# A change to a kernel

A Trainium2 kernel in raw Bass. Each change is traced through the code before it is run; then its result is given, and at the end why.

## The inputs

From the reference program:

~~~python
kernel_name = 'mk_gnn_preln_d4_gnn_r8_e9ac5d'
~~~

The reference program's inputs, by name, type and shape:

~~~text
x: float32 [12500, 64]
src: int32 [212500]
dst: int32 [212500]
edge_attr_16: float32 [212500, 16]
edge_weight: float32 [212500]
L0_gnn_W_l: float32 [64, 64]
L0_gnn_W_r: float32 [64, 64]
L0_gnn_att: float32 [64]
L0_gnn_bias: float32 [64]
L2_gnn_Wq: float32 [144, 64]
L2_gnn_bq: float32 [64]
L2_gnn_W0: float32 [144, 64]
L2_gnn_b0: float32 [64]
L2_gnn_g0: float32 [64]
L2_gnn_beta0: float32 [64]
L2_gnn_W1: float32 [64, 64]
L2_gnn_b1: float32 [64]
L2_gnn_g1: float32 [64]
L2_gnn_beta1: float32 [64]
L2_gnn_Wf: float32 [64, 1]
L2_gnn_bf: float32 [1]
L3_gnn_W_self: float32 [64, 64]
L3_gnn_b_self: float32 [64]
L3_gnn_W_neigh: float32 [64, 64]
L3_gnn_b_neigh: float32 [64]
~~~

## The kernel

This version passes the check below. Parts that the changes do not touch are left out, as marked.

~~~python
from contextlib import ExitStack
from collections import namedtuple
import numpy as np
import concourse.bass as bass
from concourse import mybir
P = 128
D = 64
F32 = mybir.dt.float32
BF16 = mybir.dt.bfloat16
I32 = mybir.dt.int32
U32 = mybir.dt.uint32
U8 = mybir.dt.uint8
# ... lines 13 to 15 left out
ds = bass.ds
EA = 16
G = 4
R = 8
CH = 3
SC = 3
RECD = 2 + EA
RECS = 3
NEG = -(2.0 ** 100)
EPS_NODE = 1e-5
EPS_MLP = 1e-6
DST, SRC = 0, 1
class Sizes:
    def __init__(self, n, e):
# ... lines 30 to 32 left out
        self.NBK = -(-(self.NB + 1) // G) * G
        self.PADKEY = self.NB * P
        self.C = -(-(e + P) // (P * CH * SC * 2)) * (CH * SC * 2)
        self.EP = self.C * P
        self.STEPS = -(-(e // P + self.NB) // (G * R)) * (G * R)
# ... lines 38 to 44 stand in the diff
    return namedtuple("Named", values.keys())(*values.values())
def after(eng, sem, value, alone=False):
    if not (isinstance(value, int) and value <= 0):
        eng.wait_ge(sem, value)
        if alone:
            eng.nop(nofuse=True)
class Links:
    def __init__(self, eng, sem, per):
        self.eng, self.sem, self.per = eng, sem, per
    def run(self, n):
        self.start, self.n = n * self.per, 0
    def __call__(self, ins):
        self.n += 1
        ins.then_inc(self.sem, 1)
        self.eng.wait_ge(self.sem, self.start + self.n)
    def end(self):
        assert self.n == self.per, self.n
# ... lines 62 to 64 left out
    return ap.unsqueeze(2).broadcast_to([P, ap.shape[1], d])
def rows_of(ap, m):
    return ap.unsqueeze(1).broadcast_to([P, m, ap.shape[1]])
class Group:
# ... lines 69 to 80 stand in the diff
        turn(t // R, t % R)
    with eng.Fori(lead, z.NIT) as it:
        for j in range(R):
            turn(it, j)
    for t in range(z.NG, z.NG + lag_max):
        turn(t // R, t % R)
def counted(eng, n, body):
# ... lines 88 to 100 stand in the diff
        (k.beta1[:], io.beta1.partition_broadcast(P)), (k.wf[:], io.Wf.partition_broadcast(P)),
        (k.wfb[:], io.bf.partition_broadcast(P)),
        (k.w3[:, 0, :], io.W_selfT), (k.w3[:, 1, :], io.W_neighT),
        (k.b3[:], io.b_self.partition_broadcast(P)), (k.b3n[:], io.b_neigh.partition_broadcast(P)),
    ]
    s = k.csem
    with nc.Block() as block:
        @block.sync
        def _(sp):
            for out, src in loads:
                sp.dma_start(out, src).then_inc(s.consts, 16)
# ... lines 112 to 119 stand in the diff
            pool.iota(k.iota[:], [[1, P]], base=0, channel_multiplier=0,
                      allow_small_or_imprecise_dtypes=True).then_inc(s.iota, 1)
            pool.iota(k.pidx[:], [[0, 1]], base=0, channel_multiplier=1,
                      allow_small_or_imprecise_dtypes=True).then_inc(s.iota, 1)
        @block.vector
        def _(v):
            link = Links(v, s.clink, 13)
            link.run(0)
            v.memset(k.wqe4[:], 0.0).then_inc(s.wqe_clear, 1)
            v.wait_ge(s.iota, 2)
# ... lines 130 to 139 left out
            v.tensor_scalar(k.w1g[:], k.w1[:], k.g0[:], None, ALU.mult).then_inc(s.weights_scaled, 1)
# ... lines 141 to 154 left out
        def _(pe):
# ... lines 156 to 158 left out
            pe.matmul(k.bank[2][0:D, 0:1], k.centre[:], k.wfcol[:], start=True, stop=True).then_inc(s.products, 1)
def norm_vector(v, k, z, link, s, n):
# ... lines 161 to 165 left out
    v.tensor_scalar(k.nstat[:, 2, :], k.nstat[:, 1, :], 1.0 / D, EPS_NODE, ALU.mult, ALU.add).then_inc(s.nvar_done, 1)
    v.wait_ge(s.nsqrt_done, n + 1)
    link(v.reciprocal(k.nstat[:, 1, :], k.nstat[:, 0, :]))
    link(v.scalar_tensor_tensor(k.hbuf, k.hbuf, 0.0, over_features(k.nstat[:, 1, :]), ALU.max, ALU.mult))
def norm_scalar(a, k, s, n):
    a.wait_ge(s.nvar_done, n + 1)
    a.activation(k.nstat[:, 0, :], k.nstat[:, 2, :], ACT.Sqrt).then_inc(s.nsqrt_done, 1)
def rank_edges(v, k, z, key, n):
    s, cc = k.s1, z.C // CH
    rank_link = s.rank_link[key]
    link = Links(v, rank_link, 13 + (2 if key == DST else 0) + 2 * z.SJ + z.NBUCK + CH * 3 * z.NBUCK)
# ... lines 177 to 180 left out
    first = link.start + link.n
    with v.Fori(0, z.NBUCK) as b:
        v.tensor_scalar(k.same[:], k.hi[:], k.iota[:, ds(b, 1)], None, ALU.is_equal, ALU.add,
                        accum_out=k.cnt[:, ds(b, 1)]).then_inc(rank_link, 1)
        v.wait_ge(rank_link, first + b + 1)
    link.n += z.NBUCK
    v.tensor_copy(k.cnt2[:], k.cnt[:]).then_inc(s.counted, 1)
# ... lines 188 to 203 left out
    last = z.NB - 1
# ... lines 205 to 211 left out
    v.scalar_tensor_tensor(k.off2[:], k.step_no[:], float(P), k.off[:], ALU.mult, ALU.add).then_inc(s.off_sum, 1)
# ... lines 213 to 217 left out
    v.tensor_scalar(k.blk128[:], k.blk[:], float(P), None, ALU.mult).then_inc(s.tables_done, 1)
    for part in range(CH):
        cols = slice(part * cc, (part + 1) * cc)
        at = link.start + link.n
        with v.Fori(0, z.NBUCK) as b:
            v.tensor_scalar(k.same[:, 0:cc], k.hi[:, cols], k.iota[:, ds(b, 1)], None, ALU.is_equal).then_inc(rank_link, 1)
# ... lines 224 to 228 left out
            v.copy_predicated(o.pos_int[:, cols], k.same[:, 0:cc], k.run[:]).then_inc(rank_link, 1)
# ... lines 230 to 233 left out
def sort_and_project(nc, io, z, k):
    s, NG25 = k.s1, z.NBK // G
    units = z.C // SC
    with nc.Block() as block:
        @block.sync
        def _(sp):
            sp.dma_start(k.x[:], io.x.rearrange("(b p) d -> p b d", p=P)).then_inc(s.x_loaded, 16)
            sp.dma_start(k.order[DST].key_int[:], io.dst.rearrange("(p c) -> p c", p=P)).then_inc(s.dst_loaded, 16)
            sp.dma_start(k.order[SRC].key_int[:], io.src.rearrange("(p c) -> p c", p=P)).then_inc(s.src_loaded, 16)
            sp.dma_start(k.w, io.w.rearrange("(p c) -> p c", p=P)).then_inc(s.w_loaded, 16)
            def tables_to_dram(n, key):
# ... lines 245 to 248 left out
                sp.dma_start(k.offs[key], k.off_dram[key].partition_broadcast(1)).then_inc(s.tables_in, 16)
                sp.dma_start(k.blks[key][:, 1:P * z.SJ + 1], k.blk_dram[key].partition_broadcast(1)).then_inc(s.tables_in, 16)
# ... lines 251 to 254 left out
            def load_attr(it, half):
                u = 2 * it + half
                after(sp, s.staged, u - 1)
                sp.dma_start(k.attr_in[:, half], attr[:, ds(u * SC, SC), :]).then_inc(s.attr_loaded[half], 16)
# ... lines 259 to 267 left out
        def _(a):
            norm_scalar(a, k, s, 0)
            a.wait_ge(s.norm_done, 1)
            def project(i):
                a.activation(k.hs[:], k.hbuf[:, ds(i * G, G), :], ACT.Copy).then_inc(s.hs_done, 1)
                a.wait_ge(s.hsT_done, i + 1)
                a.activation(k.hTn[:], k.bank[6][0:D, :], ACT.Copy).then_inc(s.hT_done, 1)
# ... lines 275 to 277 left out
                a.activation(k.tab[:, ds(i * G, G), 0:D], pr[:, :, D:2 * D], ACT.Copy).then_inc(s.xl_done, 1)
            with a.Fori(0, NG25) as i:
                project(i)
            def stage(key, n, it, half):
# ... lines 282 to 286 left out
                if key == DST:
                    a.wait_ge(s.attr_loaded[half], 16 * (it + 1))
# ... lines 289 to 293 left out
                a.activation(k.pos_st[:, half], o.pos_int[:, cols], ACT.Copy).then_inc(s.staged, 1)
# ... lines 295 to 308 left out
        def _(pe):
            def project(i):
# ... lines 311 to 314 left out
                pe.wait_ge(s.hT_done, i + 1)
# ... lines 316 to 321 left out
            def count_sums(n):
                pe.wait_ge(s.counted, n + 1)
                pe.matmul(k.bank[0][:, 0:z.NBUCK], k.before[:], k.cnt2[:], start=True, stop=True)
                pe.matmul(k.bank[1][:, 0:z.NBUCK], k.ones[:], k.cnt2[:], start=True, stop=True).then_inc(s.count_sums, 1)
# ... lines 326 to 329 left out
        def _(v):
# ... lines 331 to 334 left out
            v.tensor_copy(k.pidx2[:], k.pidx[:]).then_inc(s.norm_done, 1)
# ... lines 336 to 348 left out
        def _(pool):
            pool.iota(k.step_no[:], [[1, z.SJ]], base=0, channel_multiplier=z.SJ,
                      allow_small_or_imprecise_dtypes=True).then_inc(s.step_no_done, 1)
            def scatter(key, it, half, n):
                u = 2 * it + half
                dram, width = (k.recd_dram, RECD) if key == DST else (k.recs_dram, RECS)
                after(pool, s.staged, n * units + u + 1, alone=True)
                for c in range(SC):
                    pool.indirect_dma_start(
                        dram, bass.IndirectOffsetOnAxis(ap=k.pos_st[:, half, c:c + 1].bitcast(U32), axis=0),
                        k.rec[:, half, c, 0:width], None).then_inc(s.scattered[half], 16)
            for n, key in ((0, DST), (1, SRC)):
                with pool.Fori(0, units // 2) as it:
                    for half in range(2):
                        scatter(key, it, half, n)
            for half in range(2):
# ... lines 365 to 375 stand in the diff
    sum_p = bank[3][:, 0:G * (D + 1)].rearrange("p (g d) -> p g d", g=G)
    me_p = bank[3][:, 2 * P + 64:2 * P + 64 + G]
    def z_p(two):
        return bank[0][:, 0:G * width] if mlp else bank[0][:, two * G * D:(two + 1) * G * D]
    def loaded(g):
        return 16 * G * g.use
    with nc.Block() as block:
        @block.sync
        def _(sp):
            sp.dma_start(k.b128[:], k.b128_dram[DST].partition_broadcast(P)).then_inc(s.table_in, 16)
            def load_windows(g):
                after(sp, s.s_done, g.c - R + 1)
                for i in range(G):
                    off = sp.value_load(k.offs[DST][0:1, ds(g.n * G + i, 1)], min_val=0, max_val=z.E)
                    sp.dma_start(k.win[:, g.at, i, :], k.recd_dram[ds(off, P), :]).then_inc(s.win_loaded[g.at], 16)
            pipelined(sp, z, layer, [(0, load_windows)])
        @block.gpsimd
        def _(pool):
            def gather(g):
                after(pool, s.s_done, g.c - R + 1, alone=True)
# ... lines 396 to 402 stand in the diff
        @block.scalar
# ... lines 404 to 455 stand in the diff
                after(pe, s.hotT_done, g.c, alone=True)
# ... lines 457 to 508 stand in the diff
            start(v.tensor_scalar(k.fresh[:, 1:z.STEPS], k.fresh[:, 1:z.STEPS], NEG, None, ALU.mult))
            start(v.memset(k.fresh[:, 0:1], NEG))
            start(v.memset(k.peak[:, 0:1], NEG))
            def one_hots(g):
# ... lines 513 to 521 left out
            def logits(g):
                after(v, s.relu_done, g.c + 1)
                v.scalar_tensor_tensor(k.tmp[:], z_p(g.two), 0.2, k.tmp[:], ALU.mult, ALU.add).then_inc(s.lr_done, 1)
                after(v, s.lr_done, g.c + 1)
                t = k.tmp[:].rearrange("p (g d) -> p g d", g=G)
# ... lines 527 to 537 stand in the diff
                link(v.tensor_tensor_scan(now, fresh, k.ms[:, g.two], k.peak[:, ds(g.n * G, 1)], ALU.add, ALU.max))
                link(v.tensor_tensor(k.dp[:], before, fresh, ALU.add))
                v.tensor_tensor(k.dd[:, g.two, 0], k.dp[:], now, ALU.subtract)
# ... lines 541 to 546 stand in the diff
                after(v, s.s_done, g.c + 1)
                v.tensor_tensor(k.ts[:], sum_p, over_features(k.cc[:, g.two, 1], D + 1), ALU.mult).then_inc(s.ts_done, 1)
                b = [v.value_load(k.blks[DST][0:1, ds(g.n * G + i, 1)], min_val=0, max_val=z.NB - 1) for i in range(G + 1)]
                nodes = [k.acc[:, ds(x, 1), :].rearrange("p a d -> p (a d)") for x in b]
                after(v, s.ts_done, g.c + 1)
                for i in range(G):
# ... lines 553 to 574 stand in the diff
            sp.dma_start(k.b128[:], k.b128_dram[SRC].partition_broadcast(P)).then_inc(s.table_in, 16)
            def load_windows(g):
                after(sp, s.w_sum, g.c - R + 1)
                for i in range(G):
                    off = sp.value_load(k.offs[SRC][0:1, ds(g.n * G + i, 1)], min_val=0, max_val=z.E)
                    sp.dma_start(k.win[:, g.at, i, 0:RECS], k.recs_dram[ds(off, P), :]).then_inc(s.win_loaded[g.at], 16)
            pipelined(sp, z, layer, [(0, load_windows)])
        @block.gpsimd
        def _(pool):
            def gather(g):
                after(pool, s.w_sum, g.c - R + 1, alone=True)
                after(pool, s.win_loaded[g.at], loaded(g), alone=True)
                for i in range(G):
# ... lines 588 to 590 left out
                    ).then_inc(s.gathered[g.at], 16)
            pipelined(pool, z, layer, [(0, gather)])
        @block.tensor
        def _(pe):
            def sums(g):
                after(pe, s.w_hot, g.c + 1, alone=True)
# ... lines 597 to 603 stand in the diff
        @block.vector
        def _(v):
            v.wait_ge(s.table_in, 16 * (layer + 1))
            def weigh(g):
                after(v, s.win_loaded[g.at], loaded(g))
                v.tensor_tensor(k.lo[:, g.two], k.win[:, g.at, :, 1], k.b128[:, ds(g.n * G, G)],
                                ALU.subtract).then_inc(s.w_lo, 1)
# ... lines 611 to 617 stand in the diff
                after(v, s.w_sum, g.c + 1)
                for i in range(G):
                    b = v.value_load(k.blks[SRC][0:1, ds(g.n * G + i + 1, 1)], min_val=0, max_val=z.NB - 1)
                    node = k.acc[:, ds(b, 1), 0:D].rearrange("p a d -> p (a d)")
                    v.tensor_tensor(node, node, sum_p(g)[:, i, :], ALU.add).then_inc(s.w_acc1, 1)
# ... lines 623 to 630 stand in the diff
    after(pe, s.h0_done, m + 1, alone=True)
    after(pe, s.hT_done[0], m, alone=True)
# ... lines 633 to 679 stand in the diff
        last = v.scalar_tensor_tensor(k.t1[:, g, :], k.bank[5][:, g * P:g * P + D], k.rstd[:, 0, g:g + 1], k.w1b[:],
                                      ALU.mult, ALU.add)
    last.then_inc(s.t_done, 1)
def mlp_h1(a, k, m):
    s = k.s
    after(a, s.t_done, m + 1)
    after(a, s.hT_p_done[1], m)
    a.activation(k.h1[:], k.t1[:], ACT.Relu).then_inc(s.h1_done, 1)
def mlp_turn1(pe, k, m):
    s = k.s
    after(pe, s.h1_done, m + 1, alone=True)
    after(pe, s.hT_done[1], m, alone=True)
# ... lines 692 to 706 stand in the diff
    last.then_inc(s.second_done, 1)
def second_p(k):
    return k.bank[7][:, 0:G * (D + 1)].rearrange("p (g d) -> p g d", g=G)
# ... lines 710 to 720 stand in the diff
    v.tensor_scalar(out, k.dot[:], k.wfb[:], 0.0, ALU.add, ALU.max).then_inc(s.logit_done, 1)
def close_layer(nc, z, k, layer, table):
    s, n = k.s, layer
    with nc.Block() as block:
        @block.vector
        def _(v):
            link = Links(v, s.close_link[layer], {0: 10, 1: 1, 2: 10}[layer] + 6)
            link.run(0)
            if layer != 1:
                v.memset(k.top[:], NEG).then_inc(s.top_set, 1)
                v.wait_ge(s.top_set, layer // 2 + 1)
                with v.Fori(0, z.NB) as b:
                    at = v.value_load(k.lasts[0:1, ds(b, 1)], min_val=0, max_val=z.STEPS)
                    v.tensor_scalar(k.top[:, ds(b, 1)], k.peak[:, ds(at, 1)], 0.0, None, ALU.add).then_inc(s.top_done, 1)
                v.wait_ge(s.top_done, z.NB * (layer // 2 + 1))
# ... lines 736 to 738 left out
                v.wait_ge(s.self_exp, layer // 2 + 1)
                c0, c1 = k.nstat[:, 0, :], k.nstat[:, 1, :]
                tmp, sums = k.tab[:, :, 0:D], k.acc[:, :, 0:D]
                link(v.tensor_tensor(k.acc[:], k.acc[:], over_features(c0, D + 1), ALU.mult))
                link(v.tensor_tensor(k.acc[:, :, D], k.acc[:, :, D], c1, ALU.add))
                v.wait_ge(s.own_in, 16 * (layer // 2 + 1))
# ... lines 745 to 757 left out
            v.memset(k.acc[:], 0.0).then_inc(s.norm_done, 1)
        @block.scalar
        def _(a):
            if layer != 1:
                a.wait_ge(s.self_diff, layer // 2 + 1)
                a.activation(k.nstat[:, 0:2, :], k.nstat[:, 0:2, :], ACT.Exp).then_inc(s.self_exp, 1)
            norm_scalar(a, k, s, n)
        @block.sync
        def _(sp):
            if layer != 1:
                own = k.xl_dram if layer == 0 else k.q_dram
                sp.dma_start(k.hbuf, own.rearrange("(b p) d -> p b d", p=P)).then_inc(s.own_in, 16)
            if table is not None:
                sp.wait_ge(s.norm_done, n + 1)
                sp.dma_start(table.rearrange("(b p) d -> p b d", p=P), k.hbuf).then_inc(s.h_out, 16)
                sp.wait_ge(s.h_out, 16 if layer == 0 else 32)
def mlp_nodes(nc, z, k):
# ... lines 775 to 781 stand in the diff
        @block.scalar
        def _(a):
            def group(i):
                a.activation(k.hs[:], k.hbuf[:, ds(i * G, G), :], ACT.Copy).then_inc(s.hs_done, 1)
                a.wait_ge(s.hsT_done, i + 1)
                a.activation(k.hTn[:], bank[3][0:D, :], ACT.Copy).then_inc(s.hTn_done, 1)
                a.wait_ge(s.ab_done, i + 1)
                after(a, s.a_out, 16 * i)
# ... lines 790 to 811 stand in the diff
        @block.tensor
        def _(pe):
            def group(i):
                after(pe, s.hs_done, i + 1, alone=True)
# ... lines 816 to 824 left out
                mlp_turn0(pe, k, 0, i)
                mlp_first(pe, k, i)
                mlp_turn1(pe, k, i)
                mlp_second(pe, k, i)
# ... lines 829 to 834 stand in the diff
                v.tensor_tensor(b_st, grouped(1), rows_of(k.bq0[:], G), ALU.add).then_inc(s.b_done, 1)
# ... lines 836 to 844 stand in the diff
    s, groups = k.s, z.NBK // G
    full = z.N // P
    with nc.Block() as block:
        @block.scalar
        def _(a):
            a.wait_ge(s.own_in, 48)
            def group(i):
                for part, src in ((0, k.hbuf), (1, k.acc)):
                    n = 2 * i + part
                    a.activation(k.hs[:], src[:, ds(i * G, G), 0:D], ACT.Copy).then_inc(s.l_hs, 1)
                    a.wait_ge(s.l_hsT, n + 1)
                    a.activation(k.hTn[:], k.bank[6][0:D, :], ACT.Copy).then_inc(s.l_hT, 1)
# ... lines 857 to 859 left out
        def _(pe):
            def group(i):
# ... lines 862 to 875 left out
        def _(v):
            link = Links(v, s.l_link, 2)
            def group(i):
# ... lines 879 to 887 left out
        def _(sp):
            sp.dma_start(k.hbuf, k.h3_dram.rearrange("(b p) d -> p b d", p=P)).then_inc(s.own_in, 16)
            sp.wait_ge(s.l_x, groups)
            sp.dma_start(io.out[0:full * P, :].rearrange("(b p) d -> p b d", p=P), k.x[:, 0:full, :]).then_inc(s.out_done, 16)
            rest = z.N - full * P
            if rest:
                sp.dma_start(io.out[full * P:z.N, :], k.x[0:rest, full, :]).then_inc(s.out_done, 16)
            sp.wait_ge(s.out_done, 32 if rest else 16)
def build(nc, io, n, e):
    z = Sizes(n, e)
# ... lines 898 to 903 stand in the diff
            return out
        def sem(name):
            return top.enter_context(nc.semaphore(name))
        def sb(name, shape, dt=F32, ctx=top):
            return ctx.enter_context(nc.sbuf_tensor(name, shape, dt))
# ... lines 909 to 919 left out
        k.b128_dram = [dram(f"b128{o}_dram", (P * z.SJ,), BF16) for o in "ds"]
        k.x = sb("x", [P, NBK, D])
        k.tab = sb("tab", [P, NBK, 2 * D])
        k.acc = sb("acc", [P, NBK, D + 1])
# ... lines 924 to 933 stand in the diff
        k.peak = sb("peak", [P, z.STEPS + 1])
        k.lasts = sb("lasts", [1, NBUCK], I32)
        k.steps = sb("steps", [4, P * z.SJ + 1], I32)
        k.offs = [k.steps[2 * o:2 * o + 1, 0:P * z.SJ] for o in (DST, SRC)]
        k.blks = [k.steps[2 * o + 1:2 * o + 2, :] for o in (DST, SRC)]
        k.ident = sb("ident", [P, P])
        k.identb = sb("identb", [P, P], BF16)
        k.iota = sb("iota", [P, P])
# ... lines 942 to 946 left out
        k.wqa = sb("wqa", [D, 2 * D])
        k.wqb = sb("wqb", [D, 2 * D])
        k.wqe4 = sb("wqe4", [G * RECD, G, 2 * D])
        k.iotab = sb("iotab", [P, P], BF16)
        k.bq0 = sb("bq0", [P, 2 * D])
# ... lines 952 to 959 left out
        k.bank = [top.enter_context(nc.psum_tensor(f"bank{i}", [P, 512], F32)) for i in range(8)]
        with ExitStack() as early:
# ... lines 962 to 972 left out
            k.before = sb("before", [P, P], ctx=early)
            k.ones = sb("ones", [P, P], ctx=early)
            k.csem = named(**{m: sem(m) for m in ("consts", "iota", "clink", "weights_scaled", "products", "wqe_clear", "wqe_in")})
# ... lines 976 to 978 left out
                pos_int=sb(f"pos_int{o}", [P, C], I32, early)) for o in "ds"]
# ... lines 980 to 982 left out
            k.run = sb("run", [P, C // CH], I32, early)
# ... lines 984 to 995 left out
            k.s1 = named(
                rank_link=[sem("rank_link_dst"), sem("rank_link_src")],
                ranked=[sem("ranked_dst"), sem("ranked_src")], tables_out=[sem("tables_out_dst"), sem("tables_out_src")],
                attr_loaded=[sem("attr_loaded0"), sem("attr_loaded1")], scattered=[sem("scattered0"), sem("scattered1")],
                **{m: sem("first_" + m) for m in (
                    "counted", "count_sums", "off_sum", "tables_done", "tables_in", "x_loaded", "dst_loaded",
                    "src_loaded", "w_loaded", "xl_done", "xl_out", "staged", "norm_done", "hs_done", "hsT_done", "hT_done",
# ... lines 1003 to 1011 stand in the diff
        k.tmp = sb("tmp", [P, G * D])
        k.ms = sb("ms", [P, 2, G])
        k.nme = sb("nme", [P, 2, G])
        k.dp = sb("dp", [P, G])
# ... lines 1016 to 1018 left out
        k.atT = sb("atT", [G * RECD, P])
        k.h0 = sb("h0", [P, 2, G, D])
        k.hT = sb("hT", [D, 2, G * P])
        k.sq = sb("sq", [P, 2, G, D])
# ... lines 1023 to 1041 stand in the diff
        close_layer(nc, z, k, 0, k.h1_dram)
        sum_edges(nc, z, k, 1, k.h1_dram)
        close_layer(nc, z, k, 1, None)
        mlp_nodes(nc, z, k)
# ... lines 1046 to 1049 left out
def kernel(**inputs):
# ... lines 1051 to 1074 left out
    for name, value in laid.items():
        value = _np.ascontiguousarray(value)
# ... lines 1077 to 1079 left out
    tensors["out"] = nc.dram_tensor("out", (n, D), F32, kind="ExternalOutput").ap()
    io = named(**tensors)
# ... lines 1082 to 1084 left out
~~~

## The check

Each version is built for the chip and then run in the instruction-level simulator with its race detector on. The run must end, and the outputs must be finite and agree with the reference within bounds. A version can fail by a data race, a semaphore race, a deadlock, NaN or inf, wrong values, a read of memory that it has not written, or a refusal by the build. The simulator fills memory that was never written with NaN and refuses most reads of bytes that still belong to an earlier tile.

## Change 1, to the kernel above

~~~diff
--- before.py
+++ after.py
@@ -38,7 +38,7 @@
         self.NG = self.STEPS // G
         self.NIT = self.NG // R
         self.SJ = -(-self.STEPS // P)
-        assert self.NIT >= 3 and self.STEPS >= self.C
+        assert self.NIT >= 4 and self.STEPS >= self.C
 class Place:
     pass
 def named(**values):
@@ -69,12 +69,12 @@
     def __init__(self, n, c, at, use):
         self.n, self.c, self.at, self.two, self.use = n, c, at, at % 2, use
 def pipelined(eng, z, layer, stages):
-    lag_max = max(lag for lag, _ in stages)
-    lead = max(-(-lag_max // R), 1)
+    lag_max = max(lag for lag, *_ in stages)
+    lead = 1 + -(-lag_max // R)
     def turn(it, j):
-        for lag, what in stages:
+        for lag, what, *more in stages:
             n = R * it + (j - lag)
-            if isinstance(n, int) and not 0 <= n < z.NG:
+            if isinstance(n, int) and not 0 <= n < z.NG + sum(more):
                 continue
             what(Group(n, (layer // 2) * z.NG + n, (j - lag) % R, layer * z.NIT + it + (j - lag) // R + 1))
     for t in range(lead * R):
@@ -88,13 +88,18 @@
     body(0)
     with eng.Fori(1, n) as i:
         body(i)
+def twice_counted(eng, n, body):
+    body(0)
+    body(1)
+    with eng.Fori(2, n) as i:
+        body(i)
 def load_constants(nc, io, z, k):
     loads = [
         (k.attw[:], io.att.partition_broadcast(P)), (k.bias0[:], io.bias.partition_broadcast(P)),
         (k.wlr[:, 0:D], io.W_l), (k.wlr[:, D:2 * D], io.W_r),
-        (k.wqa[:, 0:D], io.Wq[0:D, :]), (k.wqa[:, D:2 * D], io.W0[0:D, :]),
-        (k.wqb[:, 0:D], io.Wq[D:2 * D, :]), (k.wqb[:, D:2 * D], io.W0[D:2 * D, :]),
-        (k.bq0[:, 0:D], io.bq.partition_broadcast(P)), (k.bq0[:, D:2 * D], io.b0.partition_broadcast(P)),
+        (k.wqa[:, 0:D], io.W0[0:D, :]), (k.wqa[:, D:2 * D], io.Wq[0:D, :]),
+        (k.wqb[:, 0:D], io.W0[D:2 * D, :]), (k.wqb[:, D:2 * D], io.Wq[D:2 * D, :]),
+        (k.bq0[:, 0:D], io.b0.partition_broadcast(P)), (k.bq0[:, D:2 * D], io.bq.partition_broadcast(P)),
         (k.w1[:], io.W1), (k.g0[:], io.g0), (k.beta0[:], io.beta0),
         (k.w1b[:], io.b1.partition_broadcast(P)), (k.g1[:], io.g1.rearrange("(p a) -> p a", a=1)),
         (k.wfcol[:], io.Wf.rearrange("(p a) -> p a", a=1)),
@@ -112,8 +117,8 @@
             sp.wait_ge(s.wqe_clear, 1)
             for g in range(G):
                 at = slice(g * RECD + 2, (g + 1) * RECD)
-                sp.dma_start(k.wqe4[at, g, 0:D], io.Wq[2 * D:2 * D + EA, :]).then_inc(s.wqe_in, 16)
-                sp.dma_start(k.wqe4[at, g, D:2 * D], io.W0[2 * D:2 * D + EA, :]).then_inc(s.wqe_in, 16)
+                sp.dma_start(k.wqe4[at, g, D:2 * D], io.Wq[2 * D:2 * D + EA, :]).then_inc(s.wqe_in, 16)
+                sp.dma_start(k.wqe4[at, g, 0:D], io.W0[2 * D:2 * D + EA, :]).then_inc(s.wqe_in, 16)
             sp.wait_ge(s.wqe_in, 32 * G)
         @block.gpsimd
         def _(pool):
@@ -365,11 +370,10 @@
                 pool.wait_ge(s.scattered[half], 16 * SC * units)
 def softmax_edges(nc, z, k, layer):
     s, bank, mlp = k.s, k.bank, layer == 2
-    first = z.NBK // G
+    first = k.first
     e_done, e0 = (s.logit_done, first) if mlp else (s.e_done, 0)
     table, width = (k.a2_dram, 2 * D) if mlp else (k.xl_dram, D)
-    late = 4 if mlp else 2
-    value = k.val if mlp else k.rows
+    columns = slice(2 * D - width, 2 * D)
     negT_p = bank[1].bitcast(BF16)[:, 0:G * P].rearrange("p (g n) -> p g n", g=G)
     atT_p = bank[1][0:G * RECD, 3 * P:4 * P]
     mx_p = bank[2].rearrange("p (g n) -> p g n", g=G)
@@ -396,7 +400,7 @@
                 after(pool, s.win_loaded[g.at], loaded(g), alone=True)
                 for i in range(G):
                     pool.indirect_dma_start(
-                        k.rows[:, g.at, i, 0:width], None, table,
+                        k.rows[:, g.at, i, columns], None, table,
                         bass.IndirectOffsetOnAxis(ap=k.win[:, g.at, i, 0:1].bitcast(U32), axis=0)
                     ).then_inc(s.gathered[g.at], 16)
             pipelined(pool, z, layer, [(0, gather)])
@@ -404,52 +408,51 @@
         def _(a):
             def mask_logits(g):
                 after(a, e_done, e0 + g.n + 1)
-                after(a, s.ehT_done, g.c - 1)
-                for i in range(G):
-                    last = a.activation(k.eh[:, g.two, i, :], k.neg[:, g.at, i, :], ACT.Identity,
+                after(a, s.ehT_done, g.c - 3)
+                for i in range(G):
+                    last = a.activation(k.eh[:, g.at % 4, i, :], k.neg[:, g.at, i, :], ACT.Identity,
                                         bias=k.e[:, g.at, i:i + 1])
                 last.then_inc(s.eh_done, 1)
             def copy_one_hots(g):
                 after(a, s.negT_done, g.c + 1)
+                after(a, s.me_done, g.c - R + 1)
                 if mlp:
+                    after(a, s.z_done, g.c)
                     a.activation(k.atT[:], atT_p, ACT.Copy)
-                a.activation(k.hotT[:, g.at % 4], negT_p, ACT.Copy, scale=-1.0 / NEG, bias=1.0).then_inc(s.hotT_done, 1)
+                a.activation(k.hotT[:, g.at], negT_p, ACT.Copy, scale=-1.0 / NEG, bias=1.0).then_inc(s.hotT_done, 1)
             def relu(g):
                 after(a, s.z_done, g.c + 1)
                 after(a, s.e_done, g.c)
                 a.activation(k.tmp[:], z_p(g.two), ACT.Relu, scale=0.8).then_inc(s.relu_done, 1)
-            def take_z(g):
-                after(a, s.z_done, g.c + 1)
-                q = z_p(0).rearrange("p (g d) -> p g d", g=G)
-                a.activation(k.val[:, g.at, :, 0:D], q[:, :, 0:D], ACT.Copy)
-                mlp_h0(a, k, q[:, :, D:2 * D], g.two, first + g.n)
             def exp_peaks(g):
                 after(a, s.dd_done, g.c + 1)
+                after(a, s.sum_link, G * (g.c - 1))
                 a.activation(k.cc[:, g.two], k.dd[:, g.two], ACT.Exp).then_inc(s.cc_done, 1)
             def exp_logits(g):
                 after(a, s.nme_done, g.c + 1)
                 after(a, s.s_done, g.c - 1)
                 after(a, s.eh_done, g.c + 1)
                 for i in range(G):
-                    last = a.activation(k.ph[:, g.two, i, :], k.eh[:, g.two, i, :], ACT.Exp,
+                    last = a.activation(k.ph[:, g.two, i, :], k.eh[:, g.at % 4, i, :], ACT.Exp,
                                         bias=k.nme[:, g.two, i:i + 1])
                 last.then_inc(s.ph_done, 1)
             if mlp:
                 pipelined(a, z, layer, [
-                    (2, lambda g: mlp_rstd_guess(a, k, 0, first + g.n)), (late, mask_logits), (3, lambda g: mlp_square1(a, k, first + g.n)),
-                    (1, copy_one_hots), (2, lambda g: mlp_h1(a, k, first + g.n)), (1, take_z), (2, lambda g: mlp_copy1(a, k, first + g.n)),
-                    (1, lambda g: mlp_copy0(a, k, first + g.n)), (3, lambda g: mlp_rstd_guess(a, k, 1, first + g.n)),
-                    (late, exp_peaks), (late, exp_logits), (1, lambda g: mlp_square0(a, k, first + g.n))])
+                    (3, lambda g: mlp_copy(a, k, 1, first + g.n)), (2, lambda g: mlp_copy(a, k, 0, first + g.n)),
+                    (1, copy_one_hots), (3, lambda g: mlp_square1(a, k, first + g.n)),
+                    (2, lambda g: mlp_square0(a, k, first + g.n)), (4, exp_logits), (3, mask_logits), (4, exp_peaks),
+                    (2, lambda g: mlp_h1(a, k, first + g.n)),
+                    (1, lambda g: mlp_h0(a, k, k.rows[:, g.at, :, 0:D], g.two, first + g.n, z_kept=True))])
             else:
-                pipelined(a, z, layer, [(late, mask_logits), (1, copy_one_hots), (1, relu), (late, exp_peaks), (late, exp_logits)])
+                pipelined(a, z, layer, [(0, copy_one_hots), (1, relu), (2, mask_logits), (4, exp_peaks), (4, exp_logits)])
         @block.tensor
         def _(pe):
             def sums(g):
-                pe.wait_ge(s.ones_set, layer // 2 + 1)
+                pe.wait_ge(s.ones_set, 1)
                 after(pe, s.ph_done, g.c + 1, alone=True)
                 after(pe, s.ts_done, g.c, alone=True)
                 for i in range(G):
-                    last = pe.matmul(sum_p[:, i, :], k.ph[:, g.two, i, :], value[:, g.at, i, 0:D + 1], start=True, stop=True)
+                    last = pe.matmul(sum_p[:, i, :], k.ph[:, g.two, i, :], k.rows[:, g.at, i, D:2 * D + 1], start=True, stop=True)
                 last.then_inc(s.s_done, 1)
             def turn_one_hots(g):
                 after(pe, s.neg_done, g.c + 1, alone=True)
@@ -457,52 +460,52 @@
                 for i in range(G):
                     last = pe.transpose(negT_p[:, i, :], k.neg[:, g.at, i, :], k.identb[:])
                 if mlp:
-                    after(pe, s.z_done, g.c, alone=True)
                     last = pe.transpose(atT_p, k.win[:, g.at].rearrange("p g c -> p (g c)"), k.ident[:])
                 last.then_inc(s.negT_done, 1)
             def turn_logits(g):
                 after(pe, s.eh_done, g.c + 1, alone=True)
                 after(pe, s.ms_done, g.c, alone=True)
                 for i in range(G):
-                    last = pe.transpose(mx_p[:, i, :], k.eh[:, g.two, i, :], k.ident[:])
+                    last = pe.transpose(mx_p[:, i, :], k.eh[:, g.at % 4, i, :], k.ident[:])
                 last.then_inc(s.ehT_done, 1)
             def add_rows(g):
-                after(pe, s.gathered[g.at], loaded(g), alone=True)
+                zp = z_p(g.two).rearrange("p (g d) -> p g d", g=G)
                 if mlp:
-                    after(pe, s.h0_done, first + g.n, alone=True)
+                    after(pe, s.z_kept, g.c - z.NG, alone=True)
                 else:
                     after(pe, s.e_done, g.c - 1, alone=True)
-                zp = z_p(g.two).rearrange("p (g d) -> p g d", g=G)
-                rows = k.rows[:, g.at, :, 0:width] if mlp else k.rows[:, g.at, :, 0:D]
-                pe.matmul(zp, k.ident[:], rows, start=True, stop=False, skip_group_check=True)
+                    after(pe, s.gathered[g.at], loaded(g), alone=True)
+                    pe.matmul(zp, k.ident[:], k.rows[:, g.at, :, columns], start=True, stop=False, skip_group_check=True)
                 after(pe, s.hotT_done, g.c + 1, alone=True)
                 if mlp:
-                    pe.matmul(z_p(0), k.atT[:], k.wqe4[:], start=False, stop=False, skip_group_check=True)
+                    pe.matmul(z_p(0), k.atT[:], k.wqe4[:], start=True, stop=False, skip_group_check=True)
                 for i in range(G):
                     b = pe.value_load(k.blks[DST][0:1, ds(g.n * G + i + 1, 1)], min_val=0, max_val=z.NB - 1)
-                    last = pe.matmul(zp[:, i, :], k.hotT[:, g.at % 4, i, :],
+                    last = pe.matmul(zp[:, i, :], k.hotT[:, g.at, i, :],
                                      k.tab[:, ds(b, 1), 0:width].rearrange("p a d -> p (a d)"),
                                      start=False, stop=(i == G - 1), skip_group_check=True)
                 last.then_inc(s.z_done, 1)
             def peaks_of_edges(g):
                 after(pe, s.ms_done, g.c + 1, alone=True)
-                for i in range(G):
-                    last = pe.matmul(me_p[:, i:i + 1], k.hotT[:, g.at % 4, i, :], k.ms[:, g.two, i:i + 1],
+                after(pe, s.nme_done, g.c, alone=True)
+                for i in range(G):
+                    last = pe.matmul(me_p[:, i:i + 1], k.hotT[:, g.at, i, :], k.ms[:, g.two, i:i + 1],
                                      start=True, stop=True)
                 last.then_inc(s.me_done, 1)
             if mlp:
                 pipelined(pe, z, layer, [
-                    (late + 1, sums), (1, turn_one_hots), (late, turn_logits), (1, add_rows),
-                    (2, lambda g: mlp_turn1(pe, k, first + g.n)), (late, peaks_of_edges), (1, lambda g: mlp_turn0(pe, k, g.two, first + g.n)),
-                    (2, lambda g: mlp_second(pe, k, first + g.n)), (1, lambda g: mlp_first(pe, k, first + g.n))])
+                    (0, turn_one_hots), (2, lambda g: mlp_turn1(pe, k, first + g.n)),
+                    (1, lambda g: mlp_turn0(pe, k, g.two, first + g.n)), (3, turn_logits),
+                    (2, lambda g: mlp_second(pe, k, first + g.n)), (1, lambda g: mlp_first(pe, k, first + g.n)),
+                    (3, peaks_of_edges), (0, add_rows), (3, sums)])
             else:
-                pipelined(pe, z, layer, [(late + 1, sums), (1, turn_one_hots), (late, turn_logits), (1, add_rows),
-                                  (late, peaks_of_edges)])
+                pipelined(pe, z, layer, [(0, turn_one_hots), (4, peaks_of_edges), (5, sums), (0, add_rows), (2, turn_logits)])
         @block.vector
         def _(v):
             start = Links(v, s.start_link, 4)
             start.run(layer // 2)
-            v.memset(value[:, :, :, D:D + 1], 1.0).then_inc(s.ones_set, 1)
+            if layer == 0:
+                v.memset(k.rows[:, :, :, 2 * D:2 * D + 1], 1.0).then_inc(s.ones_set, 1)
             link = Links(v, s.peak_link, 2)
             v.wait_ge(s.table_in, 16 * (layer + 1))
             start(v.tensor_tensor(k.fresh[:, 1:z.STEPS], k.b128[:, 1:z.STEPS], k.b128[:, 0:z.STEPS - 1], ALU.not_equal))
@@ -527,11 +530,12 @@
                 v.tensor_tensor(t, t, rows_of(k.attw[:], G), ALU.mult).then_inc(s.att_done, 1)
                 after(v, s.att_done, g.c + 1)
                 v.tensor_reduce(k.e[:, g.at], t, AX, ALU.add).then_inc(s.e_done, 1)
-            def step_peaks(g):
+            def peaks(g):
+                link.run(g.c)
                 after(v, s.ehT_done, g.c + 1)
+                after(v, s.me_done, g.c - 1)
                 v.tensor_reduce(k.ms[:, g.two], mx_p, AX, ALU.max).then_inc(s.ms_done, 1)
-            def running_peaks(g):
-                link.run(g.c)
+                after(v, s.cc_done, g.c - 1)
                 after(v, s.ms_done, g.c + 1)
                 before, now = k.peak[:, ds(g.n * G, G)], k.peak[:, ds(g.n * G + 1, G)]
                 fresh = k.fresh[:, ds(g.n * G, G)]
@@ -541,6 +545,7 @@
                 v.tensor_tensor(k.dd[:, g.two, 1], k.ms[:, g.two], now, ALU.subtract).then_inc(s.dd_done, 1)
             def minus_peaks_of_edges(g):
                 after(v, s.me_done, g.c + 1)
+                after(v, s.ph_done, g.c - 1)
                 v.tensor_scalar(k.nme[:, g.two], me_p, -1.0, None, ALU.mult).then_inc(s.nme_done, 1)
             def add_sums(g):
                 after(v, s.cc_done, g.c + 1)
@@ -553,22 +558,26 @@
                     v.scalar_tensor_tensor(nodes[i + 1], nodes[i], k.cc[:, g.two, 0, i:i + 1], k.ts[:, i, :],
                                            ALU.mult, ALU.add).then_inc(s.sum_link, 1)
                     v.wait_ge(s.sum_link, g.c * G + i + 1)
+            def add_gathered(g):
+                after(v, s.gathered[g.at], loaded(g))
+                after(v, s.z_done, g.c + 1)
+                v.tensor_tensor(k.rows[:, g.at, :, 0:2 * D], bank[0].rearrange("p (g d) -> p g d", g=G),
+                                k.rows[:, g.at, :, 0:2 * D], ALU.add).then_inc(s.z_kept, 1)
             if mlp:
                 pipelined(v, z, layer, [
-                    (0, one_hots), (2, lambda g: mlp_t(v, k, first + g.n)), (late, step_peaks), (late, running_peaks),
-                    (late, minus_peaks_of_edges), (3, lambda g: mlp_var(v, k, 1, first + g.n)), (late + 1, add_sums),
-                    (3, lambda g: mlp_logit(v, k, k.e[:, g.at], first + g.n)), (1, lambda g: mlp_var(v, k, 0, first + g.n))])
+                    (0, one_hots), (3, lambda g: mlp_sums(v, k, 1, first + g.n)), (2, lambda g: mlp_sums(v, k, 0, first + g.n)),
+                    (2, lambda g: mlp_rstd(v, k, first * 2 + g.n), 1), (4, minus_peaks_of_edges),
+                    (2, lambda g: mlp_t(v, k, first + g.n)), (3, lambda g: mlp_logit(v, k, k.e[:, g.at], first + g.n)),
+                    (1, add_gathered), (4, add_sums), (3, peaks)])
             else:
-                pipelined(v, z, layer, [
-                    (0, one_hots), (late, step_peaks), (late, running_peaks), (late, minus_peaks_of_edges),
-                    (1, logits), (late + 1, add_sums)])
+                pipelined(v, z, layer, [(3, logits), (0, one_hots), (4, peaks), (5, minus_peaks_of_edges), (6, add_sums)])
 def sum_edges(nc, z, k, layer, table):
     s = k.s
     def loaded(g):
         return 16 * G * g.use
     def sum_p(g):
         return k.bank[g.two][:, 0:G * D].rearrange("p (g d) -> p g d", g=G)
-    weighted = (k.eh, k.ph)
+    weighted = k.ph
     with nc.Block() as block:
         @block.sync
         def _(sp):
@@ -597,7 +606,7 @@
                 after(pe, s.w_acc, g.c - 1, alone=True)
                 after(pe, s.gathered[g.at], loaded(g), alone=True)
                 for i in range(G):
-                    last = pe.matmul(sum_p(g)[:, i, :], weighted[0][:, g.two, i, :], k.rows[:, g.at, i, 0:D],
+                    last = pe.matmul(sum_p(g)[:, i, :], weighted[:, g.two, i, :], k.rows[:, g.at, i, 0:D],
                                      start=True, stop=True)
                 last.then_inc(s.w_sum, 1)
             pipelined(pe, z, layer, [(1, sums)])
@@ -611,7 +620,7 @@
                 after(v, s.w_lo, g.c + 1)
                 after(v, s.w_sum, g.c - 1)
                 for i in range(G):
-                    last = v.tensor_scalar(weighted[0][:, g.two, i, :], k.iota[:], k.lo[:, g.two, i:i + 1],
+                    last = v.tensor_scalar(weighted[:, g.two, i, :], k.iota[:], k.lo[:, g.two, i:i + 1],
                                            k.win[:, g.at, i, 2:3], ALU.is_equal, ALU.mult)
                 last.then_inc(s.w_hot, 1)
             def add_sums(g):
@@ -623,8 +632,11 @@
                     v.wait_ge(s.w_acc1, g.c * G + i + 1)
                 v.memset(k.pidx2[:], 0.0).then_inc(s.w_acc, 1)
             pipelined(v, z, layer, [(0, weigh), (2, add_sums)])
-def mlp_h0(a, k, z, two, m):
-    s = k.s
+def mlp_h0(a, k, z, two, m, z_kept=False):
+    s = k.s
+    if z_kept:
+        after(a, s.z_kept, m - k.first + 1)
+    after(a, s.hT_p_done[0], m - 1)
     a.activation(k.h0[:, two], z, ACT.Relu).then_inc(s.h0_done, 1)
 def mlp_turn0(pe, k, two, m):
     s = k.s
@@ -633,47 +645,43 @@
     for g in range(G):
         last = pe.transpose(k.bank[4][0:D, g * P:(g + 1) * P], k.h0[:, two, g, :], k.ident[:])
     last.then_inc(s.hT_p_done[0], 1)
-def mlp_copy0(a, k, m):
-    s = k.s
-    after(a, s.hT_p_done[0], m + 1)
-    a.activation(k.hT[:, 0], k.bank[4][0:D, :], ACT.Copy).then_inc(s.hT_done[0], 1)
+def mlp_copy(a, k, norm, m):
+    s = k.s
+    after(a, s.hT_p_done[norm], m + 1)
+    after(a, (s.first_done, s.second_done)[norm], m)
+    a.activation(k.hT[:, norm], k.bank[(4, 6)[norm]][0:D, :], ACT.Copy).then_inc(s.hT_done[norm], 1)
 def mlp_first(pe, k, m):
     s = k.s
     after(pe, s.hT_done[0], m + 1, alone=True)
     after(pe, s.t_done, m, alone=True)
+    after(pe, s.sq_done[0], m, alone=True)
     for g in range(G):
         last = pe.matmul(k.bank[5][:, g * P:(g + 1) * P], k.hT[:, 0, g * P:(g + 1) * P], k.w1c[:], start=True, stop=True)
     last.then_inc(s.first_done, 1)
 def mlp_square0(a, k, m):
     s = k.s
     after(a, s.first_done, m + 1)
-    after(a, s.var_done[0], m)
+    after(a, s.ss_done[0], m)
     hc = k.bank[5].rearrange("p (g d) -> p g d", g=G)[:, :, D:2 * D]
     a.activation(k.sq[:, 0], hc, ACT.Square).then_inc(s.sq_done[0], 1)
-def mlp_var(v, k, norm, m):
+def mlp_sums(v, k, norm, m):
     s = k.s
     after(v, s.sq_done[norm], m + 1)
     v.tensor_reduce(k.ss[:, norm], k.sq[:, norm], AX, ALU.add).then_inc(s.ss_done[norm], 1)
-    after(v, s.ss_done[norm], m + 1)
-    v.tensor_scalar(k.var[:, norm], k.ss[:, norm], 1.0 / D, EPS_MLP, ALU.mult, ALU.add).then_inc(s.var_done[norm], 1)
-def mlp_rstd_guess(a, k, norm, m):
-    s = k.s
-    after(a, s.var_done[norm], m + 1)
-    a.activation(k.lnv[:, norm], k.var[:, norm], ACT.Ln).then_inc(s.ln_done[norm], 1)
-    after(a, s.ln_done[norm], m + 1)
-    a.activation(k.guess[:, norm], k.lnv[:, norm], ACT.Exp, scale=-0.5).then_inc(s.guess_done[norm], 1)
-def newton(v, k, norm, m):
-    s = k.s
-    link = Links(v, s.newton_link[norm], 3)
-    link.run(m)
-    after(v, s.guess_done[norm], m + 1)
-    r, out = k.guess[:, norm], k.rstd[:, norm]
-    link(v.tensor_tensor(out, r, r, ALU.mult))
-    link(v.scalar_tensor_tensor(out, out, -0.5, k.var[:, norm], ALU.mult, ALU.mult))
-    link(v.scalar_tensor_tensor(out, out, 1.5, r, ALU.add, ALU.mult))
+def mlp_rstd(v, k, n):
+    link = Links(v, k.s.newton_link, 12)
+    link.run(n)
+    r, rr, var = k.rstd[:], k.yy[:], k.var[:]
+    link(v.tensor_scalar(var, k.ss[:], 1.0 / D, EPS_MLP, ALU.mult, ALU.add))
+    link(v.tensor_scalar(rr.bitcast(I32), var.bitcast(I32), 1, None, ALU.logical_shift_right))
+    link(v.tensor_scalar(r.bitcast(I32), rr.bitcast(I32), -1.0, float(0x5F3759DF), ALU.mult, ALU.add))
+    for _ in range(3):
+        link(v.tensor_tensor(rr, r, r, ALU.mult))
+        link(v.scalar_tensor_tensor(rr, rr, -0.5, var, ALU.mult, ALU.mult))
+        link(v.scalar_tensor_tensor(r, rr, 1.5, r, ALU.add, ALU.mult))
+    link.end()
 def mlp_t(v, k, m):
     s = k.s
-    newton(v, k, 0, m)
     after(v, s.first_done, m + 1)
     after(v, s.h1_done, m)
     for g in range(G):
@@ -692,15 +700,11 @@
     for g in range(G):
         last = pe.transpose(k.bank[6][0:D, g * P:(g + 1) * P], k.h1[:, g, :], k.ident[:])
     last.then_inc(s.hT_p_done[1], 1)
-def mlp_copy1(a, k, m):
-    s = k.s
-    after(a, s.hT_p_done[1], m + 1)
-    after(a, s.second_done, m)
-    a.activation(k.hT[:, 1], k.bank[6][0:D, :], ACT.Copy).then_inc(s.hT_done[1], 1)
 def mlp_second(pe, k, m):
     s = k.s
     after(pe, s.hT_done[1], m + 1, alone=True)
     after(pe, s.logit_done, m, alone=True)
+    after(pe, s.sq_done[1], m, alone=True)
     for g in range(G):
         last = pe.matmul(k.bank[7][:, g * (D + 1):(g + 1) * (D + 1)], k.hT[:, 1, g * P:(g + 1) * P], k.w2c[:],
                          start=True, stop=True)
@@ -710,11 +714,10 @@
 def mlp_square1(a, k, m):
     s = k.s
     after(a, s.second_done, m + 1)
-    after(a, s.var_done[1], m)
+    after(a, s.ss_done[1], m)
     a.activation(k.sq[:, 1], second_p(k)[:, :, 0:D], ACT.Square).then_inc(s.sq_done[1], 1)
 def mlp_logit(v, k, out, m):
     s = k.s
-    newton(v, k, 1, m)
     after(v, s.second_done, m + 1)
     v.tensor_tensor(k.dot[:], second_p(k)[:, :, D], k.rstd[:, 1], ALU.mult).then_inc(s.dot_done, 1)
     after(v, s.dot_done, m + 1)
@@ -775,7 +778,7 @@
     s, groups, bank = k.s, z.NBK // G, k.bank
     dst = k.a2_dram.rearrange("(b p) d -> p b d", p=P)
     own = k.q_dram.rearrange("(b p) d -> p b d", p=P)
-    a_st, b_st, zs = k.rows[:, 0], k.rows[:, 1], k.rows[:, 2]
+    a_st, b_st, zs = [k.rows[:, r, :, 0:2 * D] for r in range(3)]
     def grouped(b):
         return bank[b].rearrange("p (g d) -> p g d", g=G)
     with nc.Block() as block:
@@ -790,22 +793,20 @@
                 a.activation(a_st, grouped(0), ACT.Copy).then_inc(s.a_done, 1)
                 after(a, s.zs_done, i + 1, alone=True)
                 a.activation(k.tab[:, ds(i * G, G), :], b_st, ACT.Copy).then_inc(s.b_kept, 1)
-                mlp_h0(a, k, zs[:, :, D:2 * D], 0, i)
-                mlp_copy0(a, k, i)
+                mlp_h0(a, k, zs[:, :, 0:D], 0, i)
+                mlp_copy(a, k, 0, i)
                 mlp_square0(a, k, i)
-                mlp_rstd_guess(a, k, 0, i)
                 mlp_h1(a, k, i)
-                mlp_copy1(a, k, i)
+                mlp_copy(a, k, 1, i)
                 mlp_square1(a, k, i)
-                mlp_rstd_guess(a, k, 1, i)
-            counted(a, groups, group)
+            twice_counted(a, groups, group)
         @block.sync
         def _(sp):
             def group(i):
                 sp.wait_ge(s.a_done, i + 1)
                 sp.dma_start(dst[:, ds(i * G, G), :], a_st).then_inc(s.a_out, 16)
                 sp.wait_ge(s.zs_done, i + 1)
-                sp.dma_start(own[:, ds(i * G, G), :], zs[:, :, 0:D]).then_inc(s.q_out, 16)
+                sp.dma_start(own[:, ds(i * G, G), :], zs[:, :, D:2 * D]).then_inc(s.q_out, 16)
             counted(sp, groups, group)
             sp.wait_ge(s.q_out, 16 * groups)
             sp.wait_ge(s.a_out, 16 * groups)
@@ -829,6 +830,8 @@
             counted(pe, groups, group)
         @block.vector
         def _(v):
+            v.memset(k.ss[:], 1.0).then_inc(s.ss_set, 1)
+            v.wait_ge(s.ss_set, 1)
             def group(i):
                 v.wait_ge(s.a_done, i + 1)
                 after(v, s.b_kept, i)
@@ -836,9 +839,11 @@
                 v.wait_ge(s.b_done, i + 1)
                 after(v, s.q_out, 16 * i)
                 v.tensor_tensor(zs, b_st, a_st, ALU.add).then_inc(s.zs_done, 1)
-                mlp_var(v, k, 0, i)
-                mlp_t(v, k, i)
-                mlp_var(v, k, 1, i)
+                for norm in range(2):
+                    mlp_sums(v, k, norm, i)
+                    mlp_rstd(v, k, 2 * i + norm)
+                    if norm == 0:
+                        mlp_t(v, k, i)
                 mlp_logit(v, k, k.eself[:, ds(i * G, G)], i)
             counted(v, groups, group)
 def last_nodes(nc, io, z, k):
@@ -898,6 +903,7 @@
     NBK, NBUCK, C = z.NBK, z.NBUCK, z.C
     with ExitStack() as top:
         k = Place()
+        k.first = NBK // G
         names = []
         def sems(**more):
             out = named()
@@ -924,10 +930,10 @@
         k.top = sb("top", [P, NBK])
         k.eself = sb("eself", [P, NBK])
         half = R * G * P // 2
-        shared = sb("shared", [P, max(NBK * D, 2 * half)])
+        shared = sb("shared", [P, max(NBK * D, 3 * half)])
         k.hbuf = shared[:, 0:NBK * D].rearrange("p (b d) -> p b d", d=D)
         k.neg = shared[:, 0:half].bitcast(BF16).rearrange("p (r g n) -> p r g n", r=R, g=G)
-        k.hotT = shared[:, half:2 * half].rearrange("p (r g n) -> p r g n", r=4, g=G)
+        k.hotT = shared[:, half:3 * half].rearrange("p (r g n) -> p r g n", r=R, g=G)
         k.nstat = sb("nstat", [P, 3, NBK])
         k.b128 = sb("b128", [P, P * z.SJ], BF16)
         k.fresh = sb("fresh", [P, z.STEPS], BF16)
@@ -1003,9 +1009,8 @@
                     "proj_done", "nlink", "nvar_done", "nsqrt_done", "step_no_done")})
             sort_and_project(nc, io, z, k)
         k.win = sb("win", [P, R, G, RECD])
-        k.rows = sb("rows", [P, R, G, 2 * D])
-        k.val = sb("val", [P, R, G, D + 1])
-        k.eh = sb("eh", [P, 2, G, P])
+        k.rows = sb("rows", [P, R, G, 2 * D + 1])
+        k.eh = sb("eh", [P, 4, G, P])
         k.ph = sb("ph", [P, 2, G, P])
         k.e = sb("e", [P, R, G])
         k.lo = sb("lo", [P, 2, G])
@@ -1023,19 +1028,19 @@
         k.t1 = sb("t1", [P, G, D])
         k.h1 = sb("h1", [P, G, D])
         k.dot = sb("dot", [P, G])
-        k.ss, k.var, k.lnv, k.guess, k.rstd = [sb(t, [P, 2, G]) for t in ("ss", "var", "lnv", "guess", "rstd")]
+        k.ss, k.var, k.yy, k.rstd = [sb(t, [P, 2, G]) for t in ("ss", "var", "yy", "rstd")]
         k.s = named(
             win_loaded=[sem(f"win_loaded{r}") for r in range(R)], gathered=[sem(f"gathered{r}") for r in range(R)],
             close_link=[sem(f"close_link{i}") for i in range(3)],
             **{m: [sem(m + "0"), sem(m + "1")] for m in (
-                "hT_done", "hT_p_done", "sq_done", "ss_done", "var_done", "ln_done", "guess_done", "newton_link")},
+                "hT_done", "hT_p_done", "sq_done", "ss_done")},
             **{m: sem(m) for m in (
                 "table_in", "s_done", "eh_done", "ehT_done", "negT_done", "hotT_done", "z_done", "e_done", "relu_done",
                 "dd_done", "cc_done", "nme_done", "ph_done", "ts_done", "neg_done", "me_done", "ms_done", "ones_set",
                 "start_link", "peak_link", "lo_done", "lr_done", "att_done", "sum_link",
                 "w_sum", "w_hot", "w_acc", "w_acc1", "w_lo",
-                "h0_done", "first_done", "t_done", "h1_done", "second_done", "dot_done", "logit_done",
-                "own_in", "q_out", "top_set", "top_done", "self_diff", "self_exp", "nvar_done", "nsqrt_done", "norm_done", "h_out",
+                "newton_link", "z_kept", "h0_done", "first_done", "t_done", "h1_done", "second_done", "dot_done", "logit_done",
+                "own_in", "q_out", "ss_set", "top_set", "top_done", "self_diff", "self_exp", "nvar_done", "nsqrt_done", "norm_done", "h_out",
                 "hs_done", "hsT_done", "hTn_done", "ab_done", "a_out", "a_done", "b_done", "zs_done", "b_kept",
                 "l_hs", "l_hsT", "l_hT", "l_y", "l_x", "l_link", "out_done")})
         softmax_edges(nc, z, k, 0)
~~~

### Trace

1. Hunks, in order.
- `Sizes` asserts `NIT >= 4`. `pipelined` gets a longer lead and optional extra trips. `twice_counted` is added.
- Wq and W0 swap halves in `wqa`, `wqb`, `bq0` and `wqe4`.
- `softmax_edges`: gathers go to `columns`, `eh` has 4 slots, `hotT` has 8, `take_z` is replaced by `add_gathered` with `z_kept`, all lags change, and waits on `me_done`, `cc_done`, `ph_done`, `nme_done` and `sum_link` are added.
- `sum_edges`: the weights move to `ph`.
- MLP helpers: `mlp_copy` replaces `mlp_copy0` and `mlp_copy1`; `mlp_sums` and `mlp_rstd` replace `mlp_var`, `mlp_rstd_guess` and `newton`.
- `mlp_nodes`: halves swapped, `ss` set to 1.0, new calls.
- Allocations: `shared`, `rows`, `eh`, `yy`. Semaphores: `newton_link` single, `z_kept` and `ss_set` new.

2. `pipelined`, layer 0: DVE has lag_max 6, so lead = 1 + 1 = 2; turns 0..15 are Python, then `Fori(2, NIT)`, then the tail NG..NG+5. With NIT >= 4 the loop has at least two trips. At it=2, j=0, lag 6: n = 10, `(j - lag) % 8` = 2, use = 2 + (-1) + 1 = 2, which matches group 10. With `sum(more)` = 1 the stage also runs n = NG; for lag 2 that is tail turn NG+2, inside NG+3. The indices hold.

3. Can layer 0 wait in a ring? ACT turn t runs hots(t), relu(t-1), mask(t-2), exp(t-4). PE turn t runs one-hots(t), peaks_of_edges(t-4), sums(t-5), add_rows(t), turn_logits(t-2). DVE turn t runs logits(t-3), one_hots(t), peaks(t-4), minus(t-5), add_sums(t-6).
- mask(t-2) needs logits(t-2), first in DVE turn t+1. DVE turn t before it needs turn_logits(t-4) of PE turn t-2, me(t-5) of PE turn t-1, and s_done(t-6) of PE turn t-1.
- Those PE items stand before add_rows(t-1), which needs e_done of group t-3, first in DVE turn t.
- relu(t) at ACT turn t+1 needs e_done of t-1, first in DVE turn t+2. DVE turn t+1 before it needs eh(t-3) from ACT turn t-1 and me(t-4) from PE turn t.
- exp_logits(t-4) needs nme(t-4) of DVE turn t+1, whose peaks(t-3) need ehT from PE turn t-1 and `cc_done` of t-5.
Every dependence leads to an earlier item, so the printed stages contain no cycle.

4. Buffers of layer 0. `eh` slot g%4 is rewritten by mask(g), which waits `ehT_done` for g-4. Its other reader, exp_logits(g-4), precedes mask(g) by two turns, and mask(g)'s `e_done` wait covers it: DVE's add_sums(g-4), ahead of logits(g), waits for `s_done` of sums(g-4), which waited for `ph_done`. `hotT` slot g%8 is read by PE in add_rows and peaks_of_edges; `after(a, s.me_done, g.c - R + 1)` covers g-8, and add_rows is earlier on PE. `nme` and `cc` get the waits `ph_done, g.c - 1` and `sum_link, G * (g.c - 1)`.

5. Who writes the ones column? `rows[..., 2*D:2*D+1]` is set in layer 0. Layer-0 gathers fill D:2D, `sum_edges` reads 0:D, and `mlp_nodes` takes `k.rows[:, r, :, 0:2 * D]`. The column survives, so waiting for `ones_set` at 1 is enough. The sums operand D:2D+1 is 65 wide, matching `sum_p`.

6. Layer 2 data. The table and `tab` now hold W0 first and Wq second. `z_p(0)` starts from the `wqe4` matmul with start=True over the whole bank, then hotT products accumulate. `add_gathered` adds bank 0 to `rows` after `gathered` and `z_done`: one PSUM input and one SBUF input, legal for VectorE. PE reuses bank 0 only after `z_kept` reaches g.c - NG = n. `mlp_h0` waits m - first + 1 = n + 1 and takes 0:D, the W0 half. `copy_one_hots` waits `z_done, g.c` before refilling `atT`. These values agree.

7. `mlp_rstd` counts: 3 + 3*3 = 12 links, equal to `Links(..., 12)`. `mlp_nodes` uses runs 2*i+norm, ending at 2*first-1; the layer uses 2*first+n. The counts are continuous. The shift gives about half of the bit pattern; the multiply-add to 0x5F3759DF rounds in fp32 by some tens of units, harmless before three Newton steps.

8. Who orders the read of `ss`? The old `mlp_var` had `after(v, s.ss_done[norm], m + 1)` between the reduce and the next instruction. That wait is removed, so each later DVE read needs its own. `mlp_sums` ends with
`v.tensor_reduce(k.ss[:, norm], ...).then_inc(s.ss_done[norm], 1)`.
`mlp_rstd` begins with `link.run(n)`, which only sets Python fields, then
`link(v.tensor_scalar(var, k.ss[:], 1.0 / D, EPS_MLP, ...))`.
`Links.__call__` receives an instruction already issued and puts `wait_ge` behind it. Nothing between the reduce and the scale waits for `ss_done`.

9. First trip in `mlp_nodes`, i = 0: DVE passes `sq_done[0]` >= 1, issues the reduce into `ss[:, 0]`, then at once the `tensor_scalar` reading `ss[:, 0]` and `ss[:, 1]`. Does same-engine order close it? The Trainium skill's VectorE page says the DRAIN does not make a same-engine read after write safe, and that a semaphore or an intervening DVE op is what removes stale reads. Neither stands here. At i = 0, norm = 1 the same pair recurs on `ss[:, 1]`. In layer 2, sums(1), sums(0), rstd follow one another; the second reduce is adjacent to the reader.

10. Could another wait imply it? `ss_done` is otherwise waited on only by ACT in `mlp_square0` and `mlp_square1`, for the following group. The `newton_link` increments come from the reader itself. `ss_set` orders only the memset. The other dependent DVE pairs, such as `dot_done` in `mlp_logit`, carry their waits.

11. Remaining places. `sq_done` waits on PE protect banks 5 and 7 against ACT's square. `t_done` and `logit_done` cover DVE's reads there. In `mlp_nodes`, `twice_counted` keeps m - 1 = 0 a Python value at i = 1. Space: `shared` grows by at most 8192 bytes and `eh` by 4096, `val` frees 8320, `rows` adds 128; the total cannot be formed.

12. Weighing: layer 0 and the build show no earlier stop. The unguarded `k.ss` read exists on every schedule and is met first in `mlp_nodes`. Stale values could also spoil the numbers, but the missing order is what the race detector should report first. The forecast is a data race on `ss` between the DVE reduce and the `tensor_scalar` of `mlp_rstd`.

Verdict before the run: it fails with a data race (chance of passing: 7 in 100).

### Result

The version failed with a data race.

~~~text
PsumBankConflict: PSUM bank conflict (core 0): Activation READ(bank0) and the earlier PE WRITE(bank0) both use PSUM bank 0, partitions 0-31, and nothing orders them: the earlier instruction is PE instruction #221 and engine Activation is only synchronized with PE instructions through #220.
Prior Instruction I-2975 :  PE Matmult out=[dt.float32@bank0_set+256:[[512, 128], [1, 256]]] in=[dt.float32@rows_set+580:[[4128, 128], [129, 4], [1, 64]], dt.float32@ident_set:[[128, 128], [1, 128]]] start_tensor_calc=True stop_tensor_calc=False tile_size=(128, 128) tile_position=(0, 0) 
Current Instruction I-2327 : ACT Activation wait:S[z_done]>=1 out=[dt.float32@tmp_set:[[256, 128], [1, 256]]] in=[dt.float32@bank0_set:[[512, 128], [1, 256]], 0, 0.8, 0] func=ActivationFunctionType.Relu  update:S[relu_done]++1
~~~

## Trying a fix

The message sets ACT's `relu` of group 0, reading `bank0` behind `z_done` >= 1, against PE's identity matmul of group 1, writing `bank0` from column 256. `z_p` puts both parities into one bank, and `e_done, g.c - 1` frees only a half. Formerly `turn_logits(g-1)` stood before `add_rows(g)`; its `eh_done` wait implied the earlier reads were over. The new PE stage list puts `add_rows` first. Layer 0 needs one bank per parity; bank 4 is idle there, and a stricter wait would give up the overlap. The same slip sits in bank 3: `peaks_of_edges(t-4)` can meet `add_sums(t-6)`, and `sums(t-5)` can meet `minus_peaks_of_edges(t-4)`. `me_p` moves to idle bank 5. The dropped `ss_done` wait of trace steps 8 to 10 returns too.

~~~diff
--- before.py
+++ after.py
@@ -379,7 +379,7 @@
     mx_p = bank[2].rearrange("p (g n) -> p g n", g=G)
     sum_p = bank[3][:, 0:G * (D + 1)].rearrange("p (g d) -> p g d", g=G)
-    me_p = bank[3][:, 2 * P + 64:2 * P + 64 + G]
+    me_p = bank[3 if mlp else 5][:, 2 * P + 64:2 * P + 64 + G]
     def z_p(two):
-        return bank[0][:, 0:G * width] if mlp else bank[0][:, two * G * D:(two + 1) * G * D]
+        return bank[0][:, 0:G * width] if mlp else bank[4 * two][:, 0:G * D]
     def loaded(g):
         return 16 * G * g.use
@@ -669,4 +669,5 @@
     after(v, s.sq_done[norm], m + 1)
     v.tensor_reduce(k.ss[:, norm], k.sq[:, norm], AX, ALU.add).then_inc(s.ss_done[norm], 1)
+    after(v, s.ss_done[norm], m + 1)
 def mlp_rstd(v, k, n):
     link = Links(v, k.s.newton_link, 12)
~~~

With a bank per parity, `e_done, g.c - 1` covers every earlier reader of the bank that `add_rows` writes. In layer 0 `ts_done` then guards bank 3 and `nme_done` bank 5. Layer 2 keeps bank 3, where `ms_done` comes after `add_sums` in DVE's turn. The `ss_done` wait follows its own increment, so it adds no ring, and no memory is added. The risk is another fault hidden behind this one, in left-out lines or the MLP stages. Chance of passing: 76 in 100.

The patched version passed the check.

The run confirms that the patched version ends and agrees with the reference; it was not run on a chip. The patch cures the bank 0 fault and keeps the new lags and the overlap, giving up only two idle banks in layer 0. "puts `add_rows` first" is loose to the point of being false: the list has `(0, add_rows), (2, turn_logits)`, behind three other stages. The `me_p` and `ss_done` hunks were not tested alone, so neither is proven.

## Why change 1 failed

The bank within a 32-partition quadrant, not the column range, is what two engines must not share without order. The Trainium skill's PSUM page says disjoint columns of one bank and quadrant still collide, with error status 1004 and wrong read data, so a chip would be harmed whenever the two overlap (not run). The place in the list is only half of it. At the new lags PE's turn with `add_rows(g)` holds `turn_logits(g-2)`, so its `eh_done` wait would not cover DVE's read of group g-1 in `logits` even if it stood first.

The trace in hindsight. The outcome was reached by a wrong cause: step 8 decided on `ss`, while the message names bank 0 in layer 0.

Step 1 is false where it says "all lags change": in layer 0 `relu`, `mask_logits`, `turn_logits` and `one_hots` keep theirs. Step 12 is false: "layer 0 and the build show no earlier stop". It also expected the race detector to report `ss` first, and it did not. Step 4 checked `eh`, `hotT`, `nme` and `cc` but no PSUM bank, so it passed over bank 0 and also bank 3, which `sum_p` and `me_p` share in the failing version.

The `ss` gap of steps 8 to 10 is real by the code and the VectorE page, but the failing run did not reach it. The patched version closes it with the wait in `mlp_sums`, and no run shows what the gap alone would have done.

Step 3 found no ring in layer 0. The patched version keeps those stages and their order, and its run ended without a deadlock.

To carry over. When a change reorders the stages of a software pipeline or alters their lags, list for each PSUM bank and quadrant every engine's access to any of its columns, and check whether the wait that separated two accesses belonged to another stage that now comes later or handles an earlier group.
